# A change to a kernel

A Trainium2 kernel in raw Bass. Each change is traced through the code before it is run; then its result is given, and at the end why.

## The reference

~~~python
import numpy as np
import jax
import jax.numpy as jnp
def _softmax(x, axis=-1):
    return jax.nn.softmax(x, axis=axis)
def _gelu(x):
    return jax.nn.gelu(x, approximate=True)
def _silu(x):
    return jax.nn.silu(x)
def _sigmoid(x):
    return jax.nn.sigmoid(x)
def _layernorm(x, axis=-1, eps=1e-05):
    m = jnp.mean(x, axis=axis, keepdims=True)
    v = jnp.var(x, axis=axis, keepdims=True)
    return (x - m) / jnp.sqrt(v + eps)
def _scatter_add(tgt, idx, src, axis=0):
    return tgt.at[idx].add(src)
def _segment_sum(src, seg, n):
    return jax.ops.segment_sum(src, seg, n)
kernel_name = 'mk_adj_ffn_d1_adj_r2_1264e5'
def setup_inputs(seed: int=0):
    np.random.seed(seed)
    _w = jnp.asarray
    def _rec_inputs():
        import jax
        import jax.numpy as jnp
        _gk = jax.random.key(seed)
        x = -0.0002928 + 1 * jax.random.normal(jax.random.fold_in(_gk, 1), (4096, 256), jnp.float32)
        _w = (1.0 + jnp.arange(4096, dtype=jnp.float32)) ** (-0.5)
        _w = _w / _w.mean()
        _pij = jnp.clip(0.00390625 * _w[:, None] * _w[None, :], 0.0, 1.0)
        _a = jax.random.uniform(jax.random.fold_in(_gk, 2), (4096, 4096)) < _pij
        _a = jnp.logical_or(_a, jnp.swapaxes(_a, -1, -2))
        _a = jnp.logical_or(_a, jnp.eye(4096, dtype=bool))
        _af = _a.astype(jnp.float32)
        _af = _af * jax.random.uniform(jax.random.fold_in(_gk, 3), (4096, 4096), jnp.float32, 0.05, 5.41998)
        adj = _af
        return (x, adj)
    x, adj = _rec_inputs()
    def _L0_gnn_setup():
        import jax, jax.numpy as jnp
        import numpy as np
        N = 4096
        D = 256
        EPS = 1e-12
        key = jax.random.key(seed)
        k1, k2 = jax.random.split(key)
        cur = jax.random.normal(k1, (N, D), dtype=jnp.float32)
        incidence_m = jax.random.normal(k2, (N, N), dtype=jnp.float32)
        return {'cur': cur, 'incidence_m': incidence_m}
    _L0_gnn_all = _L0_gnn_setup()
    _L0_gnn_in = {k: v for k, v in _L0_gnn_all.items() if k in ()}
    del _L0_gnn_all
    def _L0_ffn_setup():
        import jax, jax.numpy as jnp
        import numpy as np
        D = 256
        F = 1024
        E = 8
        K = 2
        B, S = (2, 2048)
        key = jax.random.key(seed)
        ks = jax.random.split(key, 8)
        sd = 1.0 / np.sqrt(D)
        sf = 1.0 / np.sqrt(F)
        return {'x': jax.random.normal(ks[0], (B, S, D), dtype=jnp.float32), 'router_w': jax.random.uniform(ks[1], (D, E), jnp.float32, -sd, sd), 'router_b': jax.random.uniform(ks[2], (E,), jnp.float32, -sd, sd), 'w1': jax.random.uniform(ks[3], (E, D, F), jnp.float32, -sd, sd), 'b1': jax.random.uniform(ks[4], (E, F), jnp.float32, -sd, sd), 'w2': jax.random.uniform(ks[5], (E, F, D), jnp.float32, -sf, sf), 'b2': jax.random.uniform(ks[6], (E, D), jnp.float32, -sf, sf)}
    _L0_ffn_all = _L0_ffn_setup()
    _L0_ffn_in = {k: v for k, v in _L0_ffn_all.items() if k in ('router_w', 'router_b', 'w1', 'b1', 'w2', 'b2')}
    del _L0_ffn_all
    return {'x': x, 'adj': adj, 'L0_ffn_router_w': _L0_ffn_in['router_w'], 'L0_ffn_router_b': _L0_ffn_in['router_b'], 'L0_ffn_w1': _L0_ffn_in['w1'], 'L0_ffn_b1': _L0_ffn_in['b1'], 'L0_ffn_w2': _L0_ffn_in['w2'], 'L0_ffn_b2': _L0_ffn_in['b2']}
def reference(x, adj, L0_ffn_router_w, L0_ffn_router_b, L0_ffn_w1, L0_ffn_b1, L0_ffn_w2, L0_ffn_b2):
    import jax
    import jax.numpy as jnp
    def _L0_gnn_ref(cur, incidence_m):
        import jax, jax.numpy as jnp
        import numpy as np
        N = 4096
        D = 256
        EPS = 1e-12
        mask = incidence_m > 0
        head = jax.lax.stop_gradient(mask.astype(incidence_m.dtype))
        head = head / jnp.maximum(jnp.sqrt(jnp.sum(head * head, axis=-1, keepdims=True)), EPS)
        inc = incidence_m + head
        edge_fea = inc @ cur
        edge_degree = jnp.sum(inc, axis=-1, keepdims=True)
        return edge_fea / edge_degree
    def _L0_ffn_ref(x, router_w, router_b, w1, b1, w2, b2):
        import jax, jax.numpy as jnp
        import numpy as np
        D = 256
        F = 1024
        E = 8
        K = 2
        B, S = (2, 2048)
        orig_shape = x.shape
        flat = x.reshape(-1, orig_shape[-1])
        logits = flat @ router_w + router_b
        gates = jax.nn.softmax(logits, axis=-1)
        top_vals, top_idx = jax.lax.top_k(gates, K)
        top_vals = top_vals / jnp.sum(top_vals, axis=-1, keepdims=True)
        onehot = jax.nn.one_hot(top_idx, E, dtype=flat.dtype)
        comb = jnp.einsum('tk,tke->te', top_vals, onehot)
        hidden = jax.nn.relu(jnp.einsum('td,edf->etf', flat, w1) + b1[:, None, :])
        eout = jnp.einsum('etf,efd->etd', hidden, w2) + b2[:, None, :]
        out = jnp.einsum('te,etd->td', comb, eout)
        return out.reshape(orig_shape)
    x = x + _L0_gnn_ref(_layernorm(x, axis=-1), adj)
    x = x + _L0_ffn_ref(_layernorm(x, axis=-1)[None], L0_ffn_router_w, L0_ffn_router_b, L0_ffn_w1, L0_ffn_b1, L0_ffn_w2, L0_ffn_b2)[0]
    return x
_drawn_inputs = setup_inputs
def setup_inputs(seed=0):
    import zlib
    import numpy as np
    out = dict(_drawn_inputs(seed))
    spreads = {}
    factors = {'L0_ffn_b1': 5.751, 'L0_ffn_b2': 4.614}
    for name, (base, spread) in spreads.items():
        noise = np.random.default_rng([zlib.crc32(name.encode()), seed]).standard_normal(out[name].shape)
        drawn = base * np.exp(spread * noise) if base else spread * noise
        out[name] = jnp.asarray(drawn.astype(out[name].dtype))
    for name, factor in factors.items():
        out[name] = (out[name] * factor).astype(out[name].dtype)
    return out
~~~

## The kernel

This version passes the check below. Parts that the changes do not touch are left out, as marked.

~~~python
from contextlib import ExitStack
import concourse.bass as bass
from concourse import mybir
ALU = mybir.AluOpType
ACT = mybir.ActivationFunctionType
AX_X = mybir.AxisListType.X
F32 = mybir.dt.float32
F32R = mybir.dt.float32r
F16 = mybir.dt.float16
BF16 = mybir.dt.bfloat16
I32 = mybir.dt.int32
U32 = mybir.dt.uint32
P = 128
LN_EPS = 1e-5
HEAD_EPS = 1e-12
PAD_ROWS = 2 * P
TINY = 1e-30
W_TOP = 2.0 ** 14
H_TOP = 2.0 ** 15
X_SCALE = 256.0
def is_static(v):
    return isinstance(v, int)
def wait(eng, semaphore, value):
    if is_static(value) and value <= 0:
        return
    eng.wait_ge(semaphore, value)
def gnn_moe_kernel(nc, x, adj, router_w, router_b, w1, b1, w2, b2, out):
    N, D = x.shape
    E, _, F = w1.shape
    DC = D // P
    JC = N // P
    NT = N // P
    RING = 4
    GROUPS = 4
    GJ = JC // GROUPS
    GW = GJ * P
    XCH = 4
    XROW = 2 * D + 2 * E
    ctx = ExitStack()
    with ctx:
        def sb(name, shape, dt, stack=ctx):
            return stack.enter_context(nc.sbuf_tensor(name, shape, dt))
        def ps(name, shape, dt, stack=ctx):
            return stack.enter_context(nc.psum_tensor(name, shape, dt))
        def sem(name):
            return ctx.enter_context(nc.semaphore(name))
        W = F * D // P
        WH = W // 2
        FC = F // P
        TT = 2 * P
        EXPERT_TILES = 2 * N // TT + E - 1
        HALVES = 2 * EXPERT_TILES
        LATE = 3
        FULL_TILES = 2 * N // TT
        EARLY = 4
        SLOTS = 2 * NT
        PADS = N + PAD_ROWS
        W_TOTAL = 2 * D - 1
        w_hl = nc.dram_tensor("split_weights", [E, 2, P, 2, W], F16, kind="Internal").ap()
        xtab = nc.dram_tensor("expert_inputs", [N, XROW // 2], U32, kind="Internal").ap()
# ... lines 61 to 86 left out
        st2 = ctx.enter_context(ExitStack())
        cur = sb("cur", [P, JC, 2, D], F32R, st2)
        cur32 = cur[:, :, :, :].bitcast(F32)
        adj_t = sb("adj_tiles", [P, RING, N], F32, st2)
        with ExitStack() as st1:
            cur_f = sb("cur_f", [P, 2, XCH, D], F32, st1)
        w_parts = sb("w_parts", [P, 2, W], F16, st2)
        mask = sb("mask", [P, 2, N], BF16, st2)
        inc_hi = sb("inc_hi", [P, 2, GW], F32R, st2)
        inc_lo = sb("inc_lo", [P, 2, GW], F32R, st2)
        stats = sb("stats", [P, 2, XCH, 6], F32, st2)
        mom = sb("mom", [P, 2, XCH, 2], F32, st2)
        sdev = sb("sdev", [P, 2, XCH], F32, st2)
        rstd = sb("rstd", [P, 2, XCH], F32, st2)
        nmr = sb("nmr", [P, 2, XCH // 2], F32, st2)
        eps_c = sb("eps_c", [P, 1], F32, st2)
        eps_row = sb("eps_row", [P, 1], F32, st2)
        eps_head = sb("eps_head", [P, 1], F32, st2)
        rw = sb("rw", [P, DC, E], F32, st2)
        rb = sb("rb", [P, E], F32, st2)
        b1_rows = sb("b1_rows", [E * FC, P], F32, st2)
        b1_sq = sb("b1_sq", [P, E, FC], F32, st2)
        b1_sum = sb("b1_sum", [P, E], F32, st2)
        cnt4 = sb("cnt4", [P, 2, GROUPS], F32, st2)
        cnt = sb("cnt", [P, 2], F32, st2)
        root = sb("root", [P, 2], F32, st2)
        rinv = sb("rinv", [P, 2], F32, st2)
        deg4 = sb("deg4", [P, 2, GROUPS], F32, st2)
        deg = sb("deg", [P, 2], F32, st2)
        rdeg = sb("rdeg", [P, 2], F32, st2)
# ... lines 117 to 129 left out
        adj_loaded = [sem(f"adj_loaded{a}") for a in range(RING)]
# ... lines 131 to 133 left out
        eps_set = sem("eps_set")
        constants_set = sem("constants_set")
        pool_waited = sem("pool_waited")
        ln_moments, ln_sdev, ln_scale, ln_scale_r, ln_chain = (
            sem("ln_moments"), sem("ln_sdev"), sem("ln_scale"), sem("ln_scale_r"), sem("ln_chain"))
        cur_f_ready, cur_f_ready_dve, cur_hi_ready, cur_ready = (
            sem("cur_f_ready"), sem("cur_f_ready_dve"), sem("cur_hi_ready"), sem("cur_ready"))
        mask_ready, count_ready, inc_ready = sem("mask_ready"), sem("count_ready"), sem("inc_ready")
        cnt_ready, root_ready, rinv_ready = sem("cnt_ready"), sem("root_ready"), sem("rinv_ready")
        transposed, hi_ready, lo_ready, multiplied = sem("transposed"), sem("hi_ready"), sem("lo_ready"), sem("multiplied")
        deg_ready, rdeg_ready, part_ready, part_x_ready = sem("deg_ready"), sem("rdeg_ready"), sem("part_ready"), sem("part_x_ready")
        x2_ready, x2_stats, x2_moments, sd_ready, rstd_ready = (
            sem("x2_ready"), sem("x2_stats"), sem("x2_moments"), sem("sd_ready"), sem("rstd_ready"))
        xn_ready, xhi_ready, xlo_ready, xnT_psum, xnT_ready = (
# ... lines 148 to 186 left out
        before = sb("before", [P, E, NT], F32, st3)
# ... lines 188 to 200 left out
        QS = SLOTS // 4
# ... lines 202 to 240 left out
        def spread(ap, shape):
            return ap.broadcast_to(shape)
        def experts_looped(eng, step):
            always = lambda s: ExitStack()
            for s in range(3):
                step(s, s % 2, always)
            with eng.Fori(0, (FULL_TILES - 4) // 2) as i:
                step(i * 2 + 3, 1, always)
                step(i * 2 + 4, 0, always)
            used = eng.value_load(tiles_used[0:1, 0:1], min_val=FULL_TILES, max_val=EXPERT_TILES)
            asked = lambda s: eng.If(used > s) if s >= FULL_TILES else ExitStack()
            for s in range(FULL_TILES - 1, EXPERT_TILES):
                step(s, s % 2, asked)
            return asked
        def resident_weights(sp):
            def load(e):
                sp.dma_start(w_res[:, e, :, :, :].rearrange("p m h w -> p m (h w)"), w_hl[e].rearrange("m p h w -> p m (h w)")
                             ).then_inc(w_arrived[e % 2], 16)
            def arrived(e):
                sp.wait_ge(w_arrived[e % 2], 16 * (e // 2 + 1))
                sp.sem_inc(w_resident, 1)
            sp.wait_ge(multiplied, GROUPS * NT)
            sp.wait_ge(w_stored, 16 * 2 * (E - 2))
            for e in range(EARLY):
# ... lines 265 to 287 left out
        def put(ins):
            steps[0] += 1
            ins.then_inc(route, 1)
        def settle():
            nc.vector.wait_ge(route, steps[0])
        def link(ins):
            put(ins)
            settle()
        def top_two(dve, t0, t1):
            V = nc.vector
# ... lines 298 to 312 left out
        def dve_routing(dve):
            V = nc.vector
            top_two(dve, NT - LATE, NT)
            dve.wait_ge(multiplied, GROUPS * NT)
            V.tensor_tensor(either[:].rearrange("p e t -> p t e"), chosen[:, 0, :, :], chosen[:, 1, :, :], ALU.add).then_inc(chosen_ready, 1)
            V.tensor_tensor(gap[:], best[:, 1, :], best[:, 0, :], ALU.subtract).then_inc(gap_ready, 1)
# ... lines 319 to 373 left out
        def pe_routing(pe):
# ... lines 375 to 378 left out
            for q in range(4):
# ... lines 380 to 382 left out
                for j in range(QS):
                    for v in range(2):
                        m = nc.tensor.matmul(idx_ps[:, 0:HALVES], lane_hot[:, q % 2, j, :], half_val[:, q % 2, j, v, :],
                                             start=(q == 0 and j == 0 and v == 0), stop=(q == 3 and j == QS - 1 and v == 1))
                m.then_inc(hot_used if q < 3 else idx_summed, 1)
        def act_routing(act):
            act.wait_ge(gap_ready, 1)
            nc.scalar.activation(gap_exp[:], gap[:], ACT.Exp).then_inc(gap_exp_ready, 1)
            for q in range(4):
                act.wait_ge(half_ready, q + 1)
                if q >= 2:
                    act.wait_ge(hot_used, q - 1)
                nc.scalar.activation(half_val[:, q % 2, :, 1, :], half_hot[:, q % 2, :, :], ACT.Copy, scale=lane_col[:, 0:1]
                                     ).then_inc(half_lo_ready, 1)
        def pool_routing(pool):
# ... lines 398 to 404 left out
            for q in range(4):
# ... lines 406 to 408 left out
                nc.gpsimd.tensor_tensor(half_val[:, q % 2, :, 0, :], half_hot[:, q % 2, :, :],
                                        spread(tok_hi[:, q * QS:(q + 1) * QS].rearrange("p (j o) -> p j o", o=1), [P, QS, HALVES]),
                                        ALU.mult).then_inc(half_hi_ready, 1)
        def tile_e(eng, s):
            return eng.value_load(tile_expert[0:1, bass.ds(s, 1)], min_val=0, max_val=E - 1)
        def pe_experts(pe):
            pe.wait_ge(routed, 1)
            def turn(s, u):
                wait(pe, gathered[u], (s // 2 + 1) * 32 if is_static(s) else (s - u) * 16 + 32)
                wait(pe, x_t_ready, s)
                for hl in range(2):
                    for c in range(DC):
                        for half in range(2):
                            m = nc.tensor.transpose(xt_ps[:, hl, c, half * P:(half + 1) * P],
                                                    x_g[:, u, half, :].bitcast(F16)[:, hl * D + c * P:hl * D + (c + 1) * P], ident16[:])
                m.then_inc(x_turned, 1)
# ... lines 425 to 454 left out
            def step(s, u, has):
                with has(s):
                    turn(s, u)
                if not is_static(s) or s >= 2:
                    with has(s - 2):
                        second_product(s - 2, u)
                with has(s):
                    first_product(s, u)
# ... lines 463 to 466 left out
        def act_experts(act):
            act.wait_ge(routed, 1)
            act.wait_ge(scaled, 1)
            def hidden(s, u):
                e = tile_e(act, s)
                for f in range(FC):
# ... lines 473 to 476 left out
                    nc.scalar.activation(h_f[:, f, :], h_ps[:, f, :], ACT.Relu, bias=b1s[:, bass.ds(e, 1), f],
                                         scale=ch[:, bass.ds(e, 1)]).then_inc(relu_ready, 1)
                    if f % (FC // 2) == FC // 2 - 1:
                        act.wait_ge(relu_ready, s * FC + f + 1)
                        if f < FC // 2:
                            wait(act, product2, s - 1)
                        fs = slice(f + 1 - FC // 2, f + 1)
                        nc.scalar.activation(h_hl[:, u, 0, fs, :], h_f[:, fs, :], ACT.Copy).then_inc(h_hi_ready, 1)
            def step(s, u, has):
                with has(s):
                    hidden(s, u)
# ... lines 488 to 516 left out
            def split_hidden(s, u):
                for h in range(2):
                    dve.wait_ge(h_hi_ready, s * 2 + h + 1)
                    fs = slice(h * FC // 2, (h + 1) * FC // 2)
                    nc.vector.tensor_tensor(h_hl[:, u, 1, fs, :], h_f[:, fs, :], h_hl[:, u, 0, fs, :], ALU.subtract
                                            ).then_inc(h_lo_ready, 1)
            def step(s, u, has):
                if is_static(s) and s == 0:
                    take_rows(0, 0, has)
                    take_rows(1, 1, has)
                elif not is_static(s) or s >= 2:
                    take_rows(s, u, has)
                with has(s):
                    split_hidden(s, u)
# ... lines 531 to 534 left out
        def pool_experts(pool):
# ... lines 536 to 540 left out
            def gather(s, u):
                wait_apart(pool, gate_copied, s - 1)
                wait_apart(pool, x_turned, s - 1)
                nc.gpsimd.tensor_copy(g_idx[:, u, :], gather_idx[:, bass.ds(s, 1), :].rearrange("p o h -> p (o h)")
                                      ).then_inc(idx_copied, 1)
                wait_apart(pool, idx_copied, s + 1)
                for half in range(2):
                    nc.gpsimd.indirect_dma_start(x_g[:, u, half, :], None, xtab[:, :],
                                                 bass.IndirectOffsetOnAxis(ap=g_idx[:, u, half:half + 1], axis=0)
                                                 ).then_inc(gathered[u], 16)
            def scatter(s, u):
                wait_apart(pool, scattered, s * 32)
                nc.gpsimd.tensor_copy(s_idx[:, u, :], scatter_idx[:, bass.ds(s, 1), :].rearrange("p o h -> p (o h)")
                                      ).then_inc(s_idx_copied, 1)
                wait_apart(pool, s_idx_copied, s + 1)
                wait_apart(pool, y_ready, s + 1)
                for half in range(2):
                    nc.gpsimd.indirect_dma_start(out[:, :], bass.IndirectOffsetOnAxis(ap=s_idx[:, u, half:half + 1], axis=0),
                                                 y[:, u, half, :], None, compute_op=ALU.add).then_inc(scattered, 16)
            def step(s, u, has):
                with has(s):
                    gather(s, u)
                if not is_static(s) or s >= 3:
                    with has(s - 3):
                        scatter(s - 3, (u + 1) % 2)
# ... lines 566 to 570 left out
            pool.wait_ge(scattered, FULL_TILES * 32)
            for s in range(FULL_TILES, EXPERT_TILES):
                with has(s):
                    pool.wait_ge(scattered, (s + 1) * 32)
                    pool.sem_inc(pool_waited, 1)
        block = ctx.enter_context(nc.Block())
        def wait_mask(eng, t, g):
            eng.wait_ge(mask_ready, t * GROUPS + g + 1)
        def tiles_looped(eng, step, first, last):
            for i in range(first):
                for u in range(4):
                    step(4 * i + u, u, i)
            with eng.Fori(first, NT // 4 - last) as i:
                for u in range(4):
                    step(i * 4 + u, u, i)
            for i in range(NT // 4 - last, NT // 4):
                for u in range(4):
                    step(4 * i + u, u, i)
        @block.sync
        def _(sp):
            def load_x(c):
                if c >= 4:
                    sp.wait_ge(cur_hi_ready, c - 3)
                sp.dma_start(x_in[:, c % 4, :, :], x[c * XCH * P:(c + 1) * XCH * P, :].rearrange("(t p) d -> p t d", p=P)
                             ).then_inc(x_loaded[c % 4], 16)
            def load_adj(t, u):
                wait(sp, transposed, GROUPS * (t - RING) + GROUPS)
                sp.dma_start(adj_t[:, u, :], adj[bass.ds(t * P, P), :]).then_inc(adj_loaded[u], 16)
            def load_res(t, u):
                wait(sp, part_x_ready, t - 1)
                sp.dma_start(x_res[:, u % 2, :], x[bass.ds(t * P, P), :]).then_inc(res_loaded[u % 2], 16)
            def load_weights(e, which):
                n = e * 2 + which
                if is_static(n) and n == 0:
                    sp.wait_ge(cur_ready, NT // XCH)
                wait(sp, w_parted, (n - 2) * 2 + 2)
                src = (w1[bass.ds(e, 1), :, :].rearrange("o (c p) f -> p (o c) f", p=P) if which == 0 else
                       w2[bass.ds(e, 1), :, :].rearrange("o (c p) d -> p (o c) d", p=P))
                sp.dma_start(w_in[:, which, :].rearrange("p (c f) -> p c f", c=DC if which == 0 else FC), src
                             ).then_inc(w_loaded[which], 16)
            def store_weights(e, which):
                sp.wait_ge(w_parted, (e * 2 + which) * 2 + 2)
                sp.dma_start(w_hl[bass.ds(e, 1), which, :, :, :].rearrange("o p h w -> p (o h) w"), w_parts[:]
                             ).then_inc(w_stored, 16)
            def step(t, u, i):
                if not is_static(t) or t + 3 < NT:
                    load_adj(t + 3, (u + 3) % 4)
                load_res(t, u)
                if u % 2 == 0:
                    if not is_static(i) or i >= 1:
                        store_weights(i - 1, u // 2)
                    load_weights(i, u // 2)
# ... lines 623 to 632 left out
        def wait_apart(pool, semaphore, value):
            if is_static(value) and value <= 0:
                return
            pool.wait_ge(semaphore, value)
            pool.sem_inc(pool_waited, 1)
        @block.gpsimd
        def _(pool):
# ... lines 640 to 643 left out
            def numbers(a, pattern, base, across):
                nc.gpsimd.iota(a, pattern, base=base, channel_multiplier=across, allow_small_or_imprecise_dtypes=True
                               ).then_inc(constants_set, 1)
# ... lines 647 to 664 left out
            def split_weights(e, which):
                n = e * 2 + which
                for h in range(2):
                    cols = slice(h * WH, (h + 1) * WH)
                    wait_apart(pool, w_hi_ready, n * 2 + h + 1)
                    nc.gpsimd.tensor_tensor(w_parts[:, 1, cols], w_in[:, which, cols], w_parts[:, 0, cols], ALU.subtract
                                            ).then_inc(w_parted, 1)
            def epilogue(t, u):
                pool.wait_ge(part_ready, t + 1)
                wait(pool, res_loaded[u % 2], (t // 2 + 1) * 16 if is_static(t) else ((t - u % 2) * 8 + 16))
                nc.gpsimd.tensor_tensor(part[:, u % 2, :], part[:, u % 2, :], x_res[:, u % 2, :], ALU.add
                                        ).then_inc(part_x_ready, 1)
            def low(t, u):
                pool.wait_ge(xhi_ready, t + 1)
                nc.gpsimd.tensor_tensor(xhl[:, u % 2, 1, :], xn[:, u % 2, :], xhl[:, u % 2, 0, :], ALU.subtract
                                        ).then_inc(xlo_ready, 1)
            def step(t, u, i):
                epilogue(t, u)
                if not is_static(t) or t >= 1:
                    low(t - 1, u - 1)
                if u == 2:
                    split_weights(i, 0)
                if u == 0 and (not is_static(i) or i >= 1):
                    split_weights(i - 1, 1)
            tiles_looped(pool, step, 1, 1)
            low(NT - 1, 3)
            pool.wait_ge(multiplied, GROUPS * NT)
            nc.gpsimd.memset(zero_rows[:], 0.0).then_inc(zeroed, 1)
            split_weights(E - 1, 1)
            pool_experts(pool)
        @block.scalar
        def _(act):
            act.dma_start(rw[:], router_w.rearrange("(c p) e -> p c e", p=P)).then_inc(consts_loaded, 16)
            act.dma_start(b1_rows[:], b1.rearrange("e (c p) -> (e c) p", p=P)).then_inc(b1_loaded, 16)
            act.dma_start(rb[:], router_b.rearrange("(o e) -> o e", o=1).broadcast_to([P, E])).then_inc(consts_loaded, 16)
            act.wait_ge(eps_set, 3)
            def ln_root(c):
                act.wait_ge(ln_moments, XCH * (c + 1))
                nc.scalar.activation(sdev[:, c % 2, :], mom[:, c % 2, :, 1], ACT.Sqrt, bias=eps_c[:, 0:1]
                                     ).then_inc(ln_sdev, 1)
            def ln_apply(c):
                act.wait_ge(ln_scale, c + 1)
                if c >= 2:
                    act.wait_ge(cur_ready, c - 1)
                for k in range(XCH // 2):
                    nc.scalar.activation(cur_f[:, c % 2, k, :], x_in[:, c % 4, k, :], ACT.Identity,
                                         bias=nmr[:, c % 2, k:k + 1], scale=rstd[:, c % 2, k:k + 1]).then_inc(cur_f_ready, 1)
                act.wait_ge(cur_f_ready, XCH // 2 * (c + 1))
                act.wait_ge(cur_f_ready_dve, XCH // 2 * (c + 1))
                nc.scalar.activation(cur[:, c * XCH:(c + 1) * XCH, 0, :], cur_f[:, c % 2, :, :], ACT.Copy
                                     ).then_inc(cur_hi_ready, 1)
            def count(t, u, g):
                wait_mask(act, t, g)
                m = mask[:, u % 2, g * GW:(g + 1) * GW]
                nc.scalar.activation(m, m, ACT.Copy, accum_out=cnt4[:, u % 2, g:g + 1]).then_inc(count_ready, 1)
            def sqrt_count(t, u):
                act.wait_ge(cnt_ready, t + 1)
                nc.scalar.activation(root[:, u % 2:u % 2 + 1], cnt[:, u % 2:u % 2 + 1], ACT.Sqrt, bias=eps_head[:, 0:1]
                                     ).then_inc(root_ready, 1)
            def split_hi(t, u, g):
                act.wait_ge(transposed, t * GROUPS + g + 1)
                wait(act, multiplied, t * GROUPS + g - 1)
                nc.scalar.activation(inc_hi[:, g % 2, :], tr_ps[:, g % 2, :], ACT.Copy).then_inc(hi_ready, 1)
            def add_half(t, u):
                b = u % 2
                act.wait_ge(multiplied, (t + 1) * GROUPS)
                act.wait_ge(rdeg_ready, t + 1)
                nc.scalar.activation(part[:, b, :], acc_ps[:, b, D:2 * D], ACT.Copy, scale=rdeg[:, b:b + 1]
                                     ).then_inc(part_ready, 1)
            def root_variance(t, u):
                act.wait_ge(x2_moments, t + 1)
                wait(act, rstd_ready, t)
                nc.scalar.activation(sd_b[:], mom_b[:, 1:2], ACT.Sqrt, bias=eps_row[:, 0:1], scale=X_SCALE ** -2
                                     ).then_inc(sd_ready, 1)
            def high(t, u):
                b = u % 2
                act.wait_ge(xn_ready, t + 1)
                if not is_static(t) or t >= 2:
                    wait(act, xhl_stored[b], (t - b) * 8)
                nc.scalar.activation(xhl[:, b, 0, :], xn[:, b, :], ACT.Copy).then_inc(xhi_ready, 1)
            def copy_transposed(t):
                act.wait_ge(xnT_psum, t + 1)
                nc.scalar.activation(xnT[:].rearrange("p c t -> p (c t)"), ep_ps[:, 0:D], ACT.Copy
                                     ).then_inc(xnT_ready, 1)
            def store(t, u):
                b = u % 2
                act.wait_ge(x2_ready, t + 1)
                act.dma_start(out[bass.ds(t * P, P), :], x2[:, b, :]).then_inc(x2_stored[b], 16)
            def store_input(t, u):
                b = u % 2
                act.wait_ge(xlo_ready, t + 1)
                act.dma_start(xtab[bass.ds(t * P, P), 0:D], xhl[:, b, :, :].rearrange("p h d -> p (h d)").bitcast(U32)
                              ).then_inc(xhl_stored[b], 16)
            def square_weights(e, which, h):
                n = e * 2 + which
                if h == 0:
                    act.wait_ge(w_loaded[which], e * 16 + 16)
                    wait(act, w_total, n)
                wait(act, w_squared, n * 2 + h)
                nc.scalar.activation(w_junk[:], w_in[:, which, h * WH:(h + 1) * WH], ACT.Square,
                                     accum_out=w_sq[:, h:h + 1]).then_inc(w_squared, 1)
            def root_weights(e, which):
                act.wait_ge(w_total, e * 2 + which + 1)
                nc.scalar.activation(w_root[:], ep_ps[:, W_TOTAL:W_TOTAL + 1], ACT.Sqrt).then_inc(w_rooted, 1)
            def high_weights(e, which, h):
                n = e * 2 + which
                act.wait_ge(w_scaled, n * 2 + h + 1)
                if h == 0:
                    wait(act, w_stored, n * 16)
                cols = slice(h * WH, (h + 1) * WH)
                nc.scalar.activation(w_parts[:, 0, cols], w_in[:, which, cols], ACT.Copy).then_inc(w_hi_ready, 1)
            def weights(u, i, g):
                if u % 2 == 0 and g >= 2 and (u == 2 or not is_static(i) or i >= 1):
                    e, which = (i, 0) if u == 2 else (i - 1, 1)
                    if g == 2:
                        root_weights(e, which)
                    else:
                        high_weights(e, which, 0)
                if u % 2 == 1 and g == 2 and (u == 3 or not is_static(i) or i >= 1):
                    high_weights(i if u == 3 else i - 1, 0 if u == 3 else 1, 1)
                if u % 2 == 1 and g % 2 == 1:
                    square_weights(i, u // 2, g // 2)
# ... lines 787 to 793 left out
            act.wait_ge(b1_summed, 1)
            nc.scalar.activation(b_norm[:], lg_ps[:, 0:E], ACT.Sqrt).then_inc(b1_rooted, 1)
            ln_root(2)
            ln_apply(2)
            ln_root(3)
            ln_apply(3)
            def step(t, u, i):
# ... lines 801 to 803 left out
                for g in range(GROUPS):
# ... lines 805 to 812 left out
                            count(1, 1, q)
                    if g == 0 and behind(1):
                        add_half(t - 1, u - 1)
                        if ahead(1):
                            count(t + 1, u + 1, GROUPS - 1)
                    if g >= 1 and ahead(2) and not start:
                        count(t + 2, u, g - 1)
                    if start and g == 3:
                        for q in range(GROUPS - 1):
                            count(2, 2, q)
                    if g == 1 and behind(2):
                        high(t - 2, u - 2)
                    if g == 2 and ahead(1):
# ... lines 826 to 851 left out
            act_experts(act)
        @block.vector
        def _(dve):
            nc.vector.memset(eps_c[:], LN_EPS).then_inc(eps_set, 1)
            nc.vector.memset(eps_row[:], LN_EPS / X_SCALE ** 2).then_inc(eps_set, 1)
            nc.vector.memset(eps_head[:], HEAD_EPS ** 2).then_inc(eps_set, 1)
            def ln_stats(c):
                dve.wait_ge(x_loaded[c % 4], 16 * (c // 4 + 1))
                for k in range(XCH):
                    nc.vector.bn_stats(stats[:, c % 2, k, :], x_in[:, c % 4, k, :]).then_inc(ln_chain, 1)
                dve.wait_ge(ln_chain, XCH * (c + 1))
                for k in range(XCH):
                    nc.vector.bn_aggr(mom[:, c % 2, k, :], stats[:, c % 2, k, :]).then_inc(ln_moments, 1)
            def ln_norm(c):
                half = XCH // 2
                dve.wait_ge(ln_sdev, c + 1)
                if c >= 2:
                    dve.wait_ge(cur_ready, c - 1)
                nc.vector.reciprocal(rstd[:, c % 2, :], sdev[:, c % 2, :]).then_inc(ln_scale_r, 1)
                dve.wait_ge(ln_scale_r, c + 1)
                nc.vector.scalar_tensor_tensor(nmr[:, c % 2, :], mom[:, c % 2, 0:half, 0], -1.0, rstd[:, c % 2, 0:half],
                                               ALU.mult, ALU.mult).then_inc(ln_scale, 1)
                for k in range(half, XCH):
                    nc.vector.tensor_scalar(cur_f[:, c % 2, k, :], x_in[:, c % 4, k, :], mom[:, c % 2, k, 0:1],
                                            rstd[:, c % 2, k:k + 1], ALU.subtract, ALU.mult).then_inc(cur_f_ready_dve, 1)
            def mask_of(t, u, g):
                if g == 0:
                    dve.wait_ge(adj_loaded[u % 4], (t // 4 + 1) * 16 if is_static(t) else (t - u % 4) * 4 + 16)
                wait(dve, inc_ready, (t - 2) * GROUPS + g + 1)
                nc.vector.tensor_scalar(mask[:, u % 2, g * GW:(g + 1) * GW], adj_t[:, u % 4, g * GW:(g + 1) * GW],
                                        0.0, None, ALU.is_gt).then_inc(mask_ready, 1)
            def head_scale(t, u):
                b = u % 2
                dve.wait_ge(count_ready, (t + 1) * GROUPS)
                nc.vector.tensor_reduce(cnt[:, b:b + 1], cnt4[:, b, :], AX_X, ALU.add).then_inc(cnt_ready, 1)
            def head_scale2(t, u):
                b = u % 2
                dve.wait_ge(root_ready, t + 1)
                nc.vector.reciprocal(rinv[:, b:b + 1], root[:, b:b + 1]).then_inc(rinv_ready, 1)
            def incidence(t, u, g):
                if g == 0:
                    dve.wait_ge(rinv_ready, t + 1)
                a = adj_t[:, u % 4, g * GW:(g + 1) * GW]
                nc.vector.scalar_tensor_tensor(a, mask[:, u % 2, g * GW:(g + 1) * GW], rinv[:, u % 2:u % 2 + 1], a,
                                               ALU.mult, ALU.add, accum_out=deg4[:, u % 2, g:g + 1]).then_inc(inc_ready, 1)
            def degree(t, u):
                b = u % 2
                dve.wait_ge(inc_ready, (t + 1) * GROUPS)
                nc.vector.tensor_reduce(deg[:, b:b + 1], deg4[:, b, :], AX_X, ALU.add).then_inc(deg_ready, 1)
            def degree2(t, u):
                b = u % 2
                dve.wait_ge(deg_ready, t + 1)
                nc.vector.reciprocal(rdeg[:, b:b + 1], deg[:, b:b + 1]).then_inc(rdeg_ready, 1)
            def split_lo(t, u, g):
                dve.wait_ge(hi_ready, t * GROUPS + g + 1)
                nc.vector.tensor_tensor(inc_lo[:, g % 2, :], tr_ps[:, g % 2, :], inc_hi[:, g % 2, :].bitcast(F32),
                                        ALU.subtract).then_inc(lo_ready, 1)
            def residual(t, u):
                b = u % 2
                dve.wait_ge(part_x_ready, t + 1)
                if not is_static(t) or t >= 2:
                    wait(dve, x2_stored[b], (t - b) * 8)
                nc.vector.scalar_tensor_tensor(x2[:, b, :], acc_ps[:, b, 0:D], rdeg[:, b:b + 1], part[:, b, :],
                                               ALU.mult, ALU.add).then_inc(x2_ready, 1)
            def row_stats(t, u):
                dve.wait_ge(x2_ready, t + 1)
                wait(dve, x2_moments, t)
                nc.vector.bn_stats(st_b[:], x2[:, u % 2, :]).then_inc(x2_stats, 1)
            def moments(t):
                nc.vector.bn_aggr(mom_b[:], st_b[:]).then_inc(x2_moments, 1)
            def norm_scale(t):
                dve.wait_ge(sd_ready, t + 1)
                wait(dve, xn_ready, t)
                nc.vector.reciprocal(rstd_b[:], sd_b[:]).then_inc(rstd_ready, 1)
            def normalise(t, u):
                b = u % 2
                dve.wait_ge(rstd_ready, t + 1)
                wait(dve, xnT_psum, t - 1)
                wait(dve, xlo_ready, t - 1)
                nc.vector.tensor_scalar(xn[:, b, :], x2[:, b, :], mom_b[:, 0:1], rstd_b[:, 0:1], ALU.subtract, ALU.mult
                                        ).then_inc(xn_ready, 1)
            def weight_scale(e, which):
                n = e * 2 + which
                dve.wait_ge(w_rooted, n + 1)
                nc.vector.tensor_scalar(w_norm[:, which, bass.ds(e, 1)], w_root[:], TINY, None, ALU.max).then_inc(w_norm_ready, 1)
                nc.vector.tensor_scalar(w_cut[:], w_root[:], TINY, 1.0 / W_TOP, ALU.max, ALU.mult).then_inc(w_cut_ready, 1)
                dve.wait_ge(w_cut_ready, n + 1)
                nc.vector.reciprocal(w_scale[:], w_cut[:]).then_inc(w_scale_ready, 1)
            def scale_weights(e, which, h):
                dve.wait_ge(w_scale_ready, e * 2 + which + 1)
                cols = w_in[:, which, h * WH:(h + 1) * WH]
                nc.vector.tensor_scalar(cols, cols, w_scale[:, 0:1], None, ALU.mult).then_inc(w_scaled, 1)
            def router(t):
                dve.wait_ge(logits_psum, t + 1)
                if is_static(t) and t == 0:
                    dve.wait_ge(consts_loaded, 32)
                lt = logits[:, bass.ds(t, 1), :].rearrange("p o e -> p (o e)")
                nc.vector.scalar_tensor_tensor(lt, lg_ps[:, 0:E], 1.0 / X_SCALE, rb[:], ALU.mult, ALU.add
                                               ).then_inc(logits_ready, 1)
# ... lines 951 to 954 left out
            dve.wait_ge(b1_turned, 1)
            nc.vector.tensor_copy(b1t[:], ep_ps[:, 0:E * FC].rearrange("p (e c) -> p e c", c=FC)).then_inc(b1_squared, 1)
            dve.wait_ge(b1_squared, 1)
            nc.vector.tensor_tensor(b1_sq[:], b1t[:], b1t[:], ALU.mult).then_inc(b1_squared, 1)
            dve.wait_ge(b1_squared, 2)
            nc.vector.tensor_reduce(b1_sum[:], b1_sq[:], AX_X, ALU.add).then_inc(b1_squared, 1)
            for g in range(GROUPS):
                mask_of(0, 0, g)
            ln_stats(2)
            head_scale(0, 0)
            ln_norm(2)
            ln_stats(3)
            head_scale2(0, 0)
            incidence(0, 0, 0)
            ln_norm(3)
            incidence(0, 0, 1)
            def step(t, u, i):
# ... lines 972 to 974 left out
                for g in range(GROUPS):
                    if start and g <= 1:
                        for c in (2 * g + 4, 2 * g + 5):
                            ln_stats(c)
                    split_lo(t, u, g)
                    if start and g <= 1:
                        incidence(t, u, g + 2)
                        for c in (2 * g + 4, 2 * g + 5):
                            ln_norm(c)
                    if start and g == 1:
                        for q in range(GROUPS):
                            mask_of(1, 1, q)
                    if start:
                        if g == 2:
                            mask_of(2, 2, 0)
                            degree(t, u)
                            head_scale(1, 1)
                        if g == 3:
                            head_scale2(1, 1)
                            degree2(t, u)
                            incidence(1, 1, 0)
                            for q in range(1, GROUPS):
                                mask_of(2, 2, q)
                            incidence(1, 1, 1)
                        continue
                    if g == 0:
                        if u == 3 or (u == 1 and (not is_static(i) or i >= 1)):
                            scale_weights(i if u == 3 else i - 1, 0 if u == 3 else 1, 1)
                        incidence(t, u, 2)
                        if behind(3):
                            router(t - 3)
                        if ahead(2):
                            mask_of(t + 2, u + 2, 0)
                    if g == 1:
                        residual(t - 1, u - 1)
                        incidence(t, u, 3)
                        row_stats(t - 1, u - 1)
                        if ahead(2):
                            mask_of(t + 2, u + 2, 1)
                        dve.wait_ge(x2_stats, t)
                        if ahead(1):
                            head_scale(t + 1, u + 1)
                        moments(t - 1)
                    if g >= 2 and ahead(2):
                        mask_of(t + 2, u + 2, g)
                    if g == 2:
                        if ahead(1):
                            head_scale2(t + 1, u + 1)
                        degree(t, u)
                        if ahead(1):
                            incidence(t + 1, u + 1, 0)
# ... lines 1026 to 1054 left out
        def _(pe):
# ... lines 1056 to 1061 left out
            def transposes(t, u, g):
                wait(pe, inc_ready, t * GROUPS + g + 1)
                wait(pe, lo_ready, t * GROUPS + g - 1)
                for j in range(GJ):
                    m = nc.tensor.transpose(tr_ps[:, g % 2, j * P:(j + 1) * P],
                                            adj_t[:, u % 4, (g * GJ + j) * P:(g * GJ + j + 1) * P], ident[:])
                m.then_inc(transposed, 1)
            def products(t, u, g):
                wait(pe, lo_ready, t * GROUPS + g + 1)
                if is_static(t) and t == 0:
                    pe.wait_ge(cur_ready, (g + 1) * GJ // XCH)
# ... lines 1073 to 1077 left out
                    def with_hi():
                        return nc.tensor.matmul(acc, inc_hi[:, g % 2, j * P:(j + 1) * P],
                                                cur[:, jc, :, :].rearrange("p h d -> p (h d)"),
                                                start=(jc == 0), stop=(jc == JC - 1))
                    def with_lo():
                        return nc.tensor.matmul(acc[:, 0:D], inc_lo[:, g % 2, j * P:(j + 1) * P], cur[:, jc, 0, :],
                                                start=False, stop=False)
# ... lines 1085 to 1091 left out
            def epilogue_transpose(t, u):
                pe.wait_ge(xn_ready, t + 1)
                wait(pe, xnT_ready, t)
                for c in range(DC):
                    m = nc.tensor.transpose(ep_ps[:, c * P:(c + 1) * P], xn[:, u % 2, c * P:(c + 1) * P], ident[:])
                m.then_inc(xnT_psum, 1)
            def epilogue_logits(t, u):
                pe.wait_ge(xnT_ready, t + 1)
                if is_static(t) and t == 0:
                    pe.wait_ge(consts_loaded, 32)
                wait(pe, logits_ready, t)
                for c in range(DC):
                    m = nc.tensor.matmul(lg_ps[:, 0:E], xnT[:, c, :], rw[:, c, :], start=(c == 0), stop=(c == DC - 1))
                m.then_inc(logits_psum, 1)
            def total_squares(e, which):
                n = e * 2 + which
                pe.wait_ge(w_squared, n * 2 + 2)
                for h in range(2):
                    m = nc.tensor.matmul(ep_ps[:, W_TOTAL:W_TOTAL + 1], ones_f[:], w_sq[:, h:h + 1], start=(h == 0), stop=(h == 1))
                m.then_inc(w_total, 1)
            transposes(0, 0, 0)
            def step(t, u, i):
                for g in range(GROUPS):
# ... lines 1115 to 1118 left out
                    if g == 1 and (not is_static(t) or t >= 2):
# ... lines 1120 to 1122 left out
                        else:
                            pe.wait_ge(w_rooted, i * 2 + (1 if u == 3 else 0))
                        epilogue_transpose(t - 2, u - 2)
                    if g == 3 and (not is_static(t) or t >= 2):
# ... lines 1127 to 1139 left out
_INS = ["x", "adj", "L0_ffn_router_w", "L0_ffn_router_b", "L0_ffn_w1", "L0_ffn_b1", "L0_ffn_w2", "L0_ffn_b2"]
def kernel(**inputs):
# ... lines 1142 to 1146 left out
    for name in _INS:
        a = _np.ascontiguousarray(inputs[name])
        arrays[f"in_{name}_dram"] = a
        args.append(nc.dram_tensor(f"in_{name}_dram", a.shape, mybir.dt.from_np(a.dtype), kind="ExternalInput").ap())
    n, d = inputs["x"].shape
    args.append(nc.dram_tensor("out_0_dram", (n + PAD_ROWS, d), F32, kind="ExternalOutput").ap())
# ... lines 1153 to 1156 left out
~~~

## The check

Each version is built for the chip and then run in the instruction-level simulator with its race detector on. The run must end, and the outputs must be finite and agree with the reference within bounds. A version can fail by a data race, a semaphore race, a deadlock, NaN or inf, wrong values, a read of memory that it has not written, or a refusal by the build. The simulator fills memory that was never written with NaN and refuses most reads of bytes that still belong to an earlier tile.

## Change 1, to the kernel above

~~~diff
--- before.py
+++ after.py
@@ -8,6 +8,7 @@
 F32R = mybir.dt.float32r
 F16 = mybir.dt.float16
 BF16 = mybir.dt.bfloat16
+U8 = mybir.dt.uint8
 I32 = mybir.dt.int32
 U32 = mybir.dt.uint32
 P = 128
@@ -18,6 +19,8 @@
 W_TOP = 2.0 ** 14
 H_TOP = 2.0 ** 15
 X_SCALE = 256.0
+MASK_SCALE = 2.0 ** 126
+MASK_BIAS = -2.0 ** -24
 def is_static(v):
     return isinstance(v, int)
 def wait(eng, semaphore, value):
@@ -91,7 +94,7 @@
         with ExitStack() as st1:
             cur_f = sb("cur_f", [P, 2, XCH, D], F32, st1)
         w_parts = sb("w_parts", [P, 2, W], F16, st2)
-        mask = sb("mask", [P, 2, N], BF16, st2)
+        mask = sb("mask", [P, 2, N], U8, st2)
         inc_hi = sb("inc_hi", [P, 2, GW], F32R, st2)
         inc_lo = sb("inc_lo", [P, 2, GW], F32R, st2)
         stats = sb("stats", [P, 2, XCH, 6], F32, st2)
@@ -102,12 +105,13 @@
         eps_c = sb("eps_c", [P, 1], F32, st2)
         eps_row = sb("eps_row", [P, 1], F32, st2)
         eps_head = sb("eps_head", [P, 1], F32, st2)
+        mask_bias = sb("mask_bias", [P, 1], F32, st2)
         rw = sb("rw", [P, DC, E], F32, st2)
         rb = sb("rb", [P, E], F32, st2)
         b1_rows = sb("b1_rows", [E * FC, P], F32, st2)
         b1_sq = sb("b1_sq", [P, E, FC], F32, st2)
         b1_sum = sb("b1_sum", [P, E], F32, st2)
-        cnt4 = sb("cnt4", [P, 2, GROUPS], F32, st2)
+        cnt4 = sb("cnt4", [P, 2, GROUPS + 1], F32, st2)
         cnt = sb("cnt", [P, 2], F32, st2)
         root = sb("root", [P, 2], F32, st2)
         rinv = sb("rinv", [P, 2], F32, st2)
@@ -138,7 +142,7 @@
             sem("ln_moments"), sem("ln_sdev"), sem("ln_scale"), sem("ln_scale_r"), sem("ln_chain"))
         cur_f_ready, cur_f_ready_dve, cur_hi_ready, cur_ready = (
             sem("cur_f_ready"), sem("cur_f_ready_dve"), sem("cur_hi_ready"), sem("cur_ready"))
-        mask_ready, count_ready, inc_ready = sem("mask_ready"), sem("count_ready"), sem("inc_ready")
+        count_ready, inc_ready = sem("count_ready"), sem("inc_ready")
         cnt_ready, root_ready, rinv_ready = sem("cnt_ready"), sem("root_ready"), sem("rinv_ready")
         transposed, hi_ready, lo_ready, multiplied = sem("transposed"), sem("hi_ready"), sem("lo_ready"), sem("multiplied")
         deg_ready, rdeg_ready, part_ready, part_x_ready = sem("deg_ready"), sem("rdeg_ready"), sem("part_ready"), sem("part_x_ready")
@@ -574,8 +578,6 @@
                     pool.wait_ge(scattered, (s + 1) * 32)
                     pool.sem_inc(pool_waited, 1)
         block = ctx.enter_context(nc.Block())
-        def wait_mask(eng, t, g):
-            eng.wait_ge(mask_ready, t * GROUPS + g + 1)
         def tiles_looped(eng, step, first, last):
             for i in range(first):
                 for u in range(4):
@@ -697,7 +699,7 @@
             act.dma_start(rw[:], router_w.rearrange("(c p) e -> p c e", p=P)).then_inc(consts_loaded, 16)
             act.dma_start(b1_rows[:], b1.rearrange("e (c p) -> (e c) p", p=P)).then_inc(b1_loaded, 16)
             act.dma_start(rb[:], router_b.rearrange("(o e) -> o e", o=1).broadcast_to([P, E])).then_inc(consts_loaded, 16)
-            act.wait_ge(eps_set, 3)
+            act.wait_ge(eps_set, 5)
             def ln_root(c):
                 act.wait_ge(ln_moments, XCH * (c + 1))
                 nc.scalar.activation(sdev[:, c % 2, :], mom[:, c % 2, :, 1], ACT.Sqrt, bias=eps_c[:, 0:1]
@@ -714,12 +716,16 @@
                 nc.scalar.activation(cur[:, c * XCH:(c + 1) * XCH, 0, :], cur_f[:, c % 2, :, :], ACT.Copy
                                      ).then_inc(cur_hi_ready, 1)
             def count(t, u, g):
-                wait_mask(act, t, g)
-                m = mask[:, u % 2, g * GW:(g + 1) * GW]
-                nc.scalar.activation(m, m, ACT.Copy, accum_out=cnt4[:, u % 2, g:g + 1]).then_inc(count_ready, 1)
+                if g == 0:
+                    act.wait_ge(adj_loaded[u % 4], (t // 4 + 1) * 16 if is_static(t) else (t - u % 4) * 4 + 16)
+                if not is_static(t) or t >= 2:
+                    act.wait_ge(inc_ready, (t - 2) * GROUPS + g + 1)
+                cols = slice(g * GW, (g + 1) * GW)
+                nc.scalar.activation(mask[:, u % 2, cols], adj_t[:, u % 4, cols], ACT.Sign, bias=mask_bias[:, 0:1], scale=MASK_SCALE,
+                                     accum_out=cnt4[:, u % 2, g:g + 1]).then_inc(count_ready, 1)
             def sqrt_count(t, u):
                 act.wait_ge(cnt_ready, t + 1)
-                nc.scalar.activation(root[:, u % 2:u % 2 + 1], cnt[:, u % 2:u % 2 + 1], ACT.Sqrt, bias=eps_head[:, 0:1]
+                nc.scalar.activation(root[:, u % 2:u % 2 + 1], cnt[:, u % 2:u % 2 + 1], ACT.Sqrt, bias=eps_head[:, 0:1], scale=0.5
                                      ).then_inc(root_ready, 1)
             def split_hi(t, u, g):
                 act.wait_ge(transposed, t * GROUPS + g + 1)
@@ -816,7 +822,7 @@
                         if ahead(1):
                             count(t + 1, u + 1, GROUPS - 1)
                     if g >= 1 and ahead(2) and not start:
-                        count(t + 2, u, g - 1)
+                        count(t + 2, u + 2, g - 1)
                     if start and g == 3:
                         for q in range(GROUPS - 1):
                             count(2, 2, q)
@@ -855,6 +861,8 @@
             nc.vector.memset(eps_c[:], LN_EPS).then_inc(eps_set, 1)
             nc.vector.memset(eps_row[:], LN_EPS / X_SCALE ** 2).then_inc(eps_set, 1)
             nc.vector.memset(eps_head[:], HEAD_EPS ** 2).then_inc(eps_set, 1)
+            nc.vector.memset(mask_bias[:], MASK_BIAS).then_inc(eps_set, 1)
+            nc.vector.memset(cnt4[:, :, GROUPS:GROUPS + 1], float(N)).then_inc(eps_set, 1)
             def ln_stats(c):
                 dve.wait_ge(x_loaded[c % 4], 16 * (c // 4 + 1))
                 for k in range(XCH):
@@ -874,12 +882,6 @@
                 for k in range(half, XCH):
                     nc.vector.tensor_scalar(cur_f[:, c % 2, k, :], x_in[:, c % 4, k, :], mom[:, c % 2, k, 0:1],
                                             rstd[:, c % 2, k:k + 1], ALU.subtract, ALU.mult).then_inc(cur_f_ready_dve, 1)
-            def mask_of(t, u, g):
-                if g == 0:
-                    dve.wait_ge(adj_loaded[u % 4], (t // 4 + 1) * 16 if is_static(t) else (t - u % 4) * 4 + 16)
-                wait(dve, inc_ready, (t - 2) * GROUPS + g + 1)
-                nc.vector.tensor_scalar(mask[:, u % 2, g * GW:(g + 1) * GW], adj_t[:, u % 4, g * GW:(g + 1) * GW],
-                                        0.0, None, ALU.is_gt).then_inc(mask_ready, 1)
             def head_scale(t, u):
                 b = u % 2
                 dve.wait_ge(count_ready, (t + 1) * GROUPS)
@@ -958,8 +960,6 @@
             nc.vector.tensor_tensor(b1_sq[:], b1t[:], b1t[:], ALU.mult).then_inc(b1_squared, 1)
             dve.wait_ge(b1_squared, 2)
             nc.vector.tensor_reduce(b1_sum[:], b1_sq[:], AX_X, ALU.add).then_inc(b1_squared, 1)
-            for g in range(GROUPS):
-                mask_of(0, 0, g)
             ln_stats(2)
             head_scale(0, 0)
             ln_norm(2)
@@ -981,20 +981,14 @@
                         incidence(t, u, g + 2)
                         for c in (2 * g + 4, 2 * g + 5):
                             ln_norm(c)
-                    if start and g == 1:
-                        for q in range(GROUPS):
-                            mask_of(1, 1, q)
                     if start:
                         if g == 2:
-                            mask_of(2, 2, 0)
                             degree(t, u)
                             head_scale(1, 1)
                         if g == 3:
                             head_scale2(1, 1)
                             degree2(t, u)
                             incidence(1, 1, 0)
-                            for q in range(1, GROUPS):
-                                mask_of(2, 2, q)
                             incidence(1, 1, 1)
                         continue
                     if g == 0:
@@ -1003,20 +997,14 @@
                         incidence(t, u, 2)
                         if behind(3):
                             router(t - 3)
-                        if ahead(2):
-                            mask_of(t + 2, u + 2, 0)
                     if g == 1:
                         residual(t - 1, u - 1)
                         incidence(t, u, 3)
                         row_stats(t - 1, u - 1)
-                        if ahead(2):
-                            mask_of(t + 2, u + 2, 1)
                         dve.wait_ge(x2_stats, t)
                         if ahead(1):
                             head_scale(t + 1, u + 1)
                         moments(t - 1)
-                    if g >= 2 and ahead(2):
-                        mask_of(t + 2, u + 2, g)
                     if g == 2:
                         if ahead(1):
                             head_scale2(t + 1, u + 1)
~~~

### Trace

1. The diff, in order.
 - Constants `U8`, `MASK_SCALE = 2.0 ** 126` and `MASK_BIAS = -2.0 ** -24`.
 - `mask` goes from BF16 to U8, 16384 to 8192 bytes per partition. `mask_bias` [P,1] is new. `cnt4` goes from [P,2,4] to [P,2,5].
 - `mask_ready` and `wait_mask` are removed.
 - `act.wait_ge(eps_set, 3)` becomes 5.
 - `count` reads `adj_t`, writes `mask` with `ACT.Sign`, accumulates into `cnt4`, and waits on `adj_loaded` and `inc_ready`.
 - `sqrt_count` gains `scale=0.5`.
 - `count(t + 2, u, g - 1)` becomes `count(t + 2, u + 2, g - 1)`.
 - Two Vector memsets are added. `mask_of` and all its calls are removed.

2. Arithmetic of the count. For an entry of 0, `Sign(0 * 2^126 - 2^-24)` is -1. For 0.05 the argument is near 4.25e36 and the sign is +1. With k positive entries of 4096 the accumulated sum is 2k - 4096. Column 4 holds 4096, so `tensor_reduce` over `cnt4[:, b, :]` gives 2k, and `scale=0.5` gives sqrt(k + 1e-24). The Trainium skill's activation-table page says that the accumulator output adds the fp32 results along the free dim, so the sum is taken before the U8 conversion. The integers stay below 2^24 and are exact.

3. Does the scale overflow? 2^126 is about 8.5e37, and times 5.42 it is about 4.6e38, above the fp32 maximum of 3.4e38, so entries above 4 become +inf inside the instruction. Infinity takes the function's special result, and sign of +inf is +1 by definition. No infinity is written to memory: outputs are the mask byte and the finite sum.

4. What does -1 become in a U8 tile? `incidence` computes `mask * rinv + a`, so the byte must be 0 for zero entries. With saturation it is 0; with wraparound it would be 255, and the incidence would be badly wrong. The Trainium skill does not say how an activation converts a negative fp32 to uint8. The change rests on saturation, visibly: the count formula treats -1 and the stored byte separately. This stays an open risk of wrong values.

5. New names and first reads. `mask_bias` and `cnt4[:, :, 4]` are written by the fourth and fifth Vector memsets, each incrementing `eps_set`. The first three increments remain, so the total is 5, and `act.wait_ge(eps_set, 5)` precedes every `count`. The Vector engine reads column 4 in `head_scale`, after `count_ready`, which follows that wait, so memset to reduce is ordered without relying on queue order. Scalar columns 0 to 3 are disjoint from column 4.

6. The slot argument. `count` now uses `u % 4` for `adj_t` and `adj_loaded`, hence `u + 2`. At t = 4i+2, u = 2: the tile is 4(i+1), slot (4 % 4) = 0, and the wait is (4i+4 - 0)*4 + 16 = 16(i+2), the (i+2)th load of slot 0. At u = 3: tile 4i+5, slot 1, (4i+5-1)*4+16 = 16(i+2). At u = 0: tile 4i+2, slot 2, 16(i+1). `count(t + 1, u + 1, GROUPS - 1)` has g = 3 and skips the `adj_loaded` wait, but g = 0 of the same tile ran earlier on the same queue. `count(1, 1, q)` and `count(2, 2, q)` carry the right slot.

7. Removed waits. `mask_of` waited on `adj_loaded` and `inc_ready`, with `mask_ready` following. Does Vector still see the loaded tile? `incidence(t, ·)` follows `head_scale(t)`, which waits `count_ready >= 4(t+1)`; those increments come from Scalar instructions after its `adj_loaded` wait. That covers both the adjacency bytes and the mask bytes, across engines. In-place `incidence` writes to `adj_t` come after all four counts of that tile, through `cnt_ready`, `root_ready` and `rinv_ready`.

8. Reuse. `count(t+2, g)` overwrites mask group g of slot t % 2. It waits `inc_ready >= 4t + g + 1`; for t+2 = 2, g = 0 that is 1, for t+2 = 31, g = 3 it is 120, each the increment of the `incidence` that read the bytes. `cnt4` of that slot was read by `head_scale(t)`, before `rinv_ready` and hence before that increment. `load_adj(t+4)` waits `transposed`, which follows `inc_ready`, which follows the count's read. No second load of a slot can be in flight while its `adj_loaded` value is awaited.

9. Deadlock. Each new Scalar wait has the same condition that `mask_of` had to meet before it raised `mask_ready`, so `count` never needs more than before, and Vector only lost waits. In the first step, `head_scale(1, 1)` needs count 8 from `count(1, 1, q)`, which needs only `adj_loaded[1] >= 16`. `count(2, 2, 0..2)` needs `inc_ready` 1 to 3, met by incidences (0,0), (0,1) and (0,2), the last at g = 0. Calls for tile 0 lie in left-out lines, which the diff leaves alone.

10. Operands. Scalar reads F32 SBUF and writes U8 SBUF; a 1-byte dtype may start anywhere. `accum_out` is F32, `bias` is [P,1] F32. Vector takes U8 as in0 with F32 in1; the Vector page says integer operands are converted to fp32. All start at partition 0.

11. Layout. The mask shrinks by 8192 bytes, so later `st2` buffers move down. `cur_f` (2*4*256*4 = 8192) is freed at once and overlaid by `w_parts` (2*2048*2 = 8192), before `mask`, so that overlap is unchanged. `cur` and `adj_t` together are 131072 bytes, also unmoved. The `st3` buffers and the rest of `st2` are left out; whether a routing buffer now overlies a still-live epilogue buffer cannot be read here, a possible data race or refused read.

12. Weighing. The printed synchronisation closes: the riskiest new access, Scalar reading `adj_t` and overwriting `mask`, is closed by `act.wait_ge(inc_ready, (t - 2) * GROUPS + g + 1)` and the `adj_loaded` wait. What remains is the U8 conversion of -1, first, and the shifted overlays, second. Neither is shown to fail. The forecast is a pass, with wrong values the likeliest alternative.

Verdict before the run: it passes the check (chance of passing: 68 in 100).

### Result

The version produced NaN or inf.

~~~text
NonfiniteError: dt.float32@adj_tiles_set:[[16384, 128], [1, 1024]]_scaled_and_biased has 2763 nonfinite elements, 2.108001708984375%
~~~

## Trying a fix

Step 3 of the trace computed this overflow but wrongly took it as harmless. The message names `adj_tiles`: row step 16384 is `RING * N`, 128 is `P`, and 1024 is `GW`, so it is one group read by `count`. The suffix `scaled_and_biased` puts the failure on the argument of `ACT.Sign`, before its result: 2763 of 131072 elements are nonfinite, which is the stated 2.108 percent.

`MASK_SCALE = 2.0 ** 126` sets it off. Entries reach 5.41998, and an entry of 4 already gives 2^128, beyond fp32.

The scale must leave the largest entry finite and still lift every positive normal above the bias. With 2^104 the smallest normal, 2^-126, becomes 2^-22, above 2^-24, and 5.42 becomes about 1.1e32. Only `count` uses this scale.

~~~diff
--- before.py
+++ after.py
@@ -20,5 +20,5 @@
 H_TOP = 2.0 ** 15
 X_SCALE = 256.0
-MASK_SCALE = 2.0 ** 126
+MASK_SCALE = 2.0 ** 104
 MASK_BIAS = -2.0 ** -24
 def is_static(v):
~~~

The argument stays finite for every entry below 2^24, while zero still gives -2^-24 and sign -1. Counts and all waits are unchanged, and the patch takes no space. The early stop may have hidden two risks: -1 stored in the U8 mask must become 0, since 255 would spoil `incidence`, and the smaller mask moves later buffers among left-out lines. Saturation is the likelier outcome, so a pass is favoured. Chance of passing: 77 in 100.

The patched version passed the check.

The run confirms the cause: only `MASK_SCALE` changed, the nonfinite argument is gone, and U8, Sign and the new waits stay; it was not run on a chip. In this simulator the U8 mask and moved buffers also pass. The patch cures the fault. It gives up positive subnormals up to 2^-128, which are no longer counted as positive; nonzero entries here start at 0.05.

## Why change 1 failed

The rule comes from the message and the check: a nonfinite scaled and biased argument of an activation fails, even if Sign would turn it finite. Before the change, `mask_of` compared `adj_t` with 0.0 by `ALU.is_gt`, with no scale that could overflow.

Chip, not run: the Trainium skill's ScalarE page says that ±Inf after the affine is short-circuited to a constant per function. Harm is unclear there, though +1 is likely for Sign.

The trace in hindsight. Step 3 went wrong. It closed the overflow with "No infinity is written to memory", assuming that only stored values are checked. The printed check fails a version for NaN or inf and does not limit this to stored values. `MASK_SCALE = 2.0 ** 126` against the 5.41998 in `setup_inputs` shows the overflow; that the argument itself is checked is shown by the message.



Step 12 dropped the point altogether and ranked the U8 conversion of -1 and the overlays in step 11 as the remaining risks. The patched version keeps both and passes, so neither fails in the simulator; for a chip they are not run. The counts in steps 6, 8 and 9 hold on recount.

To carry over. When a change folds a large scale into an activation, multiply it by the input that is largest in magnitude, add the bias and compare with the fp32 limit; an overflow in the scaled and biased argument fails this check even if the function's result is finite.
